# A change to a kernel

A Trainium2 kernel in Tile for eight cores. Each change is traced through the code before it is run; then its result is given, and at the end why.

## The inputs

From the reference program:

~~~python
kernel_name = 'mk_vit_tower_cls_d1_tok_img256_r4_7a7680'
~~~

The reference program's inputs, by name, type and shape, before any split over the cores:

~~~text
x: bfloat16 [8, 64, 64, 64]
cls_tok: bfloat16 [1, 1, 64]
L0_tok_conv1_w: bfloat16 [16, 64]
L0_tok_conv1_b: bfloat16 [16]
L0_tok_bn_gamma: bfloat16 [16]
L0_tok_bn_beta: bfloat16 [16]
L0_tok_bn_mean: bfloat16 [16]
L0_tok_bn_var: bfloat16 [16]
L0_tok_conv2_w: bfloat16 [9, 16]
L0_tok_conv2_b: bfloat16 [9]
L0_attn_W_Q: bfloat16 [64, 64]
L0_attn_W_K: bfloat16 [64, 64]
L0_attn_W_V: bfloat16 [64, 64]
L0_ffn_attention_mask: bfloat16 [8, 1, 1, 1024]
L0_ffn_wr: bfloat16 [64, 1]
L0_ffn_br: bfloat16 [1]
L0_ffn_w1: bfloat16 [64, 256]
L0_ffn_b1: bfloat16 [256]
L0_ffn_w2: bfloat16 [256, 64]
L0_ffn_b2: bfloat16 [64]
~~~

## The kernel

This version passes the check below. Parts that the changes do not touch are left out, as marked.

~~~python
import numpy as np
import ml_dtypes
from concourse import bass, mybir
from concourse.libnrt import (
    get_dma_mask_from_physical,
    logical_to_physical_core_id,
    PhysicalAddress,
)
BF = mybir.dt.bfloat16
F32 = mybir.dt.float32
ACT = mybir.ActivationFunctionType
ALU = mybir.AluOpType
AX = mybir.AxisListType
bf16 = ml_dtypes.bfloat16
GAMMA = 0.96875
EPS = 1e-5
KSEL = 2047
T = 16
ROUNDS = 4
C0 = (-6.25, -4.5, -3.0, -2.0, -1.25, -0.75, -0.375, -0.125, 0.125, 0.375, 0.75, 1.25, 2.0, 3.0, 4.5, 6.25)
def input_shard_spec():
    return {"x": (("core_a", "core_b", "hbm"), None, None, None)}
def _tables():
    d = np.arange(0, 64, 2, dtype=np.float64)
    inv = 1.0 / 10000.0 ** (d / 64)
    base = (d + 0.4 * 64) / (1.4 * 64)
    a = GAMMA * base ** (1.0 / 512.0)
    t = np.arange(4096)
    n = t + 1.0
    p = (t % 128) + 1.0
    ang = (n[None, :].astype(np.float32) * inv[:, None].astype(np.float32)).astype(np.float64)
    co, si = np.cos(ang), np.sin(ang)
    fq = a[:, None] ** (p[None, :] - 64.0)
    fk = 1.0 / fq
    sgn = np.array([-1.0, 1.0])
    def expand(tab, f, signed):
        v = tab * f
        out = np.empty((64, 4096))
        out[0::2] = v * (sgn[0] if signed else 1.0)
        out[1::2] = v * (sgn[1] if signed else 1.0)
        o5 = out.reshape(64, 4, 2, 512)
        return np.concatenate([o5[:, :, 0].reshape(64, 2048), o5[:, :, 1].reshape(64, 2048)], axis=0)
    tabs = np.stack([expand(co, fq, 0), expand(si, fq, 1), expand(co, fk, 0), expand(si, fk, 1)], axis=1)
    aa = np.repeat(a, 2)
    aa = np.concatenate([aa, aa])
    return tabs.astype(bf16), (aa ** 128).astype(np.float32), (aa ** 64).astype(np.float32)
def _consts():
    idn = np.eye(128)
    shm = np.zeros((128, 128))
    shp = np.zeros((128, 128))
    for b in (0, 64):
        for w in range(64):
            if w - 1 >= 0:
                shm[b + w - 1, b + w] = 1.0
            if w + 1 < 64:
                shp[b + w + 1, b + w] = 1.0
    c64 = np.eye(64) - 1.0 / 64
    cblk = np.zeros((128, 128))
    cblk[:64, :64] = c64
    cblk[64:, 64:] = c64
    cdup = np.zeros((128, 128))
    cdup[:64, :64] = c64
    cdup[:64, 64:] = c64
    tri = np.triu(np.ones((128, 128)))
    ones = np.ones((128, 128))
    blk = np.zeros((128, 128))
    blk[:64, :64] = 1.0 / 64
    blk[64:, 64:] = 1.0 / 64
    mg = np.zeros((128, 8))
    mg[np.arange(128), np.arange(128) // 16] = 1.0
    rsel = np.zeros((128, 128))
    rsel[np.arange(128) % 16, np.arange(128)] = 1.0
    sel = np.zeros((128, 2, 4, 8, 2))
    for c in range(64):
        for hh in range(2):
            sel[2 * c + hh, (c // 8) % 2, c // 16, c % 8, hh] = 1.0
    mhh = np.zeros((128, 2))
    mhh[0::2, 0] = 1.0
    mhh[1::2, 1] = 1.0
    first = [idn, rsel, sel.reshape(128, 128), mg, mhh]
    rest = [shm, shp, cblk, cdup, tri, ones, blk]
    return np.concatenate(first, axis=1).astype(bf16), np.concatenate(rest, axis=1).astype(bf16)
def kernel(tc, ins, outs):
    nc = tc.nc
    out = outs[0]
    tabs_np, a128_np, a64_np = _tables()
    tabs_np = tabs_np.reshape(128, 4, 4, 512).transpose(2, 0, 1, 3).reshape(4, 128, 2048)
    ca_np, cb_np = _consts()
    edges = np.array((-8.25,) + C0 + (8.25,))
# ... lines 90 to 92 left out
    sd_c = np.zeros((128, 2 * nsd))
# ... lines 94 to 96 left out
    oneh_c = np.zeros((128, T))
    oneh_c[np.arange(128), rep_] = 1.0
    scal_c = np.concatenate(
        [
            (np.array(C0)[rep_] + 8.25)[:, None],
            np.tile(width[:-1], (128, 1)),
            np.tile(width[1:] - width[:-1], (128, 1)),
            width[0] * sd_c,
        ],
        axis=1,
    )
    smallf = np.concatenate([a128_np[:, None], a64_np[:, None], oneh_c, sd_c, scal_c], axis=1).astype(np.float32)
    nsmall = smallf.shape[1]
    nscal = scal_c.shape[1]
    d_tabs = nc.inline_tensor(np.ascontiguousarray(tabs_np), name="tabs")
    d_ca = nc.inline_tensor(ca_np, name="ca")
    d_cb = nc.inline_tensor(cb_np, name="cb")
    d_smf = nc.inline_tensor(smallf, name="smf")
    import contextlib
    with contextlib.ExitStack() as es:
        P = es.enter_context(tc.tile_pool(name="main", bufs=1))
        PR = es.enter_context(tc.tile_pool(name="rot", bufs=3))
        PSA = es.enter_context(tc.psum_pool(name="psa", bufs=4))
        PSB = es.enter_context(tc.psum_pool(name="psb", bufs=3))
        PSC = es.enter_context(tc.psum_pool(name="psc", bufs=1))
        def bankA(name, shape=(128, 512), dt=F32):
            return PSA.tile(list(shape), dt, tag="A", name=name)
        def bankB(name, shape=(128, 512), dt=F32):
            return PSB.tile(list(shape), dt, tag="B", name=name)
        def bankC(name, shape=(128, 512), dt=F32):
            return PSC.tile(list(shape), dt, tag="C", name=name)
        recv = P.tile([128, 4, 8, 2, 256], BF, name="recv")
        recvc = P.tile([1, 8, 64], BF, name="recvc")
        x = ins["x"]
        nc.scalar.preload_act_table_set("natural_log_exp_and_others")
        xc = P.tile([128, 32, 64], BF, name="xc", tag="xc")
        ca = P.tile([128, ca_np.shape[1]], BF, name="ca")
        cb_ = P.tile([128, cb_np.shape[1]], BF, name="cb_")
        w1raw = P.tile([16, 64], BF, name="w1raw")
        vecs = P.tile([16, 5], BF, name="vecs")
        w2raw = P.tile([9, 16], BF, name="w2raw")
        b2k = P.tile([128, 9], BF, name="b2k")
        smf = P.tile([128, nsmall], F32, name="smf")
        wall = P.tile([64, 192], BF, name="wall")
        wf1 = P.tile([64, 256], BF, name="wf1")
        wf2 = P.tile([128, 2, 64], BF, name="wf2")
        tabs = P.tile([128, 4, 4, 512], BF, name="tabs", tag="t16")
        c0b = P.tile([1, 64], BF, name="c0b")
        wr = P.tile([64, 1], BF, name="wr")
        br = P.tile([128, 1], BF, name="br")
        b1f = P.tile([128, 2], BF, name="b1f")
        b2row = P.tile([1, 8, 64], BF, name="b2row")
        b2f = b2row[:, 0]
        nc.gpsimd.dma_start(out=smf[:], in_=d_smf[:])
        nc.sync.dma_start(out=w1raw[:], in_=ins["L0_tok_conv1_w"][:])
        nc.scalar.dma_start(out=ca[:], in_=d_ca[:])
        for a in range(2):
            nc.sync.dma_start(
                out=xc[:, 16 * a : 16 * a + 16].rearrange("p r w -> p (r w)"),
                in_=x[0].rearrange("c (a r) w -> (c a) (r w)", a=2)[:, 1024 * a : 1024 * a + 1024],
            )
        for i, nme in enumerate(["bn_var", "bn_gamma", "bn_mean", "conv1_b", "bn_beta"]):
            eng = nc.gpsimd if i < 3 else nc.sync
            eng.dma_start(out=vecs[:, i : i + 1], in_=ins["L0_tok_" + nme][:].unsqueeze(1))
        nc.sync.dma_start(out=w2raw[:], in_=ins["L0_tok_conv2_w"][:])
        nc.gpsimd.dma_start(out=b2k[:], in_=ins["L0_tok_conv2_b"][:].partition_broadcast(128))
        nc.sync.dma_start(out=cb_[:], in_=d_cb[:])
        for i, nme in enumerate(["W_Q", "W_K", "W_V"]):
            nc.sync.dma_start(out=wall[:, 64 * i : 64 * i + 64], in_=ins["L0_attn_" + nme][:])
        nc.gpsimd.dma_start(out=c0b[:], in_=ins["cls_tok"][0])
        nc.sync.dma_start(out=tabs[:, 0], in_=d_tabs[0].rearrange("p (a c) -> p a c", a=4))
        nc.sync.dma_start(out=tabs[:, 1], in_=d_tabs[1].rearrange("p (a c) -> p a c", a=4))
        nc.sync.dma_start(out=wf1[:], in_=ins["L0_ffn_w1"][:])
        nc.sync.dma_start(out=wf2[:], in_=ins["L0_ffn_w2"][:].rearrange("(a p) d -> p a d", p=128))
        nc.sync.dma_start(out=tabs[:, 2], in_=d_tabs[2].rearrange("p (a c) -> p a c", a=4))
        nc.sync.dma_start(out=tabs[:, 3], in_=d_tabs[3].rearrange("p (a c) -> p a c", a=4))
        nc.gpsimd.dma_start(out=wr[:], in_=ins["L0_ffn_wr"][:])
        nc.gpsimd.dma_start(out=br[:], in_=ins["L0_ffn_br"][:].partition_broadcast(128))
        nc.gpsimd.dma_start(out=b1f[:], in_=ins["L0_ffn_b1"][:].rearrange("(a p) -> p a", p=128))
        nc.gpsimd.dma_start(out=b2row[:], in_=ins["L0_ffn_b2"][:].unsqueeze(0).unsqueeze(0).to_broadcast([1, 8, 64]))
        a128 = smf[:, 0:1]
        a64 = smf[:, 1:2]
        oneh = smf[:, 2 : 2 + T]
        sd_k = smf[:, 2 + T : 2 + T + 2 * nsd]
        scal_k = smf[:, 2 + T + 2 * nsd :]
        idn = ca[:, 0:128]
        rsel = ca[0:16, 128:256]
        sel = ca[:, 256:384].rearrange("p (k n) -> p k n", k=2)
        mg = ca[:, 384:392]
        mhh = ca[:, 392:394]
        shm = cb_[:, 0:128]
        shp = cb_[:, 128:256]
        cblk = cb_[:, 256:384]
        cdup = cb_[0:64, 384:512]
        tri = cb_[:, 512:640]
        ones = cb_[:, 640:768]
        blk = cb_[:, 768:896]
        shift = {0: shm, 1: idn, 2: shp}
        zw = P.tile([128, 512], BF, name="zw")
        nc.vector.memset(zw[:], 0.0)
        for i in range(6):
            wu = bankA("warm")
            nc.tensor.matmul(wu[:], lhsT=zw[:, 0:128], rhs=zw[:], start=True, stop=True)
        epst = P.tile([128, 1], F32, name="epst")
        nc.vector.memset(epst[:], EPS)
        w1pad = P.tile([128, 4, 144], BF, name="w1pad")
        nc.vector.memset(w1pad[:], 0.0)
        y = P.tile([128, 8, 66], BF, name="y")
        nc.vector.memset(y[:, :, 0:1], 0.0)
        nc.vector.memset(y[:, :, 65:66], 0.0)
        xt = P.tile([128, 32, 66], BF, name="xt")
        nc.vector.memset(xt[:, :, 0:1], 0.0)
        nc.vector.memset(xt[:, :, 65:66], 0.0)
        wblk = P.tile([128, 5, 128], BF, name="wblk")
        nc.vector.memset(wblk[:], 0.0)
        vpad = P.tile([128, 16, 2, 128], BF, name="vpad")
        nc.vector.memset(vpad[:, :, 0, 64:128], 0.0)
        nc.vector.memset(vpad[:, :, 1, 0:64], 0.0)
        w1f = P.tile([128, 2, 256], BF, name="w1f")
        nc.vector.memset(w1f[:], 0.0)
        wrb = P.tile([128, 2], BF, name="wrb")
        nc.vector.memset(wrb[:], 0.0)
        wgt = P.tile([128, 33], F32, name="wgt")
        nc.vector.memset(wgt[:, 32:33], -3.0e38)
        wrg = P.tile([128, 640], BF, name="wrg")
        nc.vector.memset(wrg[:], 0.0)
        dec = P.tile([128, 64, 9], F32, name="dec")
        nc.vector.memset(dec[:], 1.0)
        w1d = P.tile([16, 64, 2], BF, name="w1d")
        nc.vector.tensor_copy(w1d[:], w1raw[:].unsqueeze(2).to_broadcast([16, 64, 2]))
        pt = bankB("w1t", [128, 128])
        nc.tensor.matmul(pt[:, 0:16], lhsT=w1d[:].rearrange("p a b -> p (a b)"), rhs=rsel[:, 0:16], start=True, stop=True)
        for hh in range(2):
            nc.vector.tensor_tensor(
                w1pad[:, :, 64 * hh : 64 * hh + 16],
                pt[:, 0:16].unsqueeze(1).to_broadcast([128, 4, 16]),
                mhh[:, hh : hh + 1].unsqueeze(2).to_broadcast([128, 4, 16]),
                ALU.mult,
            )
        pv = bankB("pv", [128, 5])
        nc.tensor.matmul(pv[:], lhsT=rsel, rhs=vecs[:], start=True, stop=True)
        vec = P.tile([128, 5], F32, name="vec")
        nc.vector.tensor_copy(vec[:], pv[:])
        bsc = P.tile([128, 2], F32, name="bsc")
        nc.scalar.activation(bsc[:, 0:1], vec[:, 0:1], ACT.Ln, bias=epst[:])
        nc.scalar.activation(bsc[:, 0:1], bsc[:, 0:1], ACT.Exp, scale=-0.5)
        nc.vector.tensor_mul(bsc[:, 0:1], bsc[:, 0:1], vec[:, 1:2])
        nc.vector.tensor_sub(bsc[:, 1:2], vec[:, 3:4], vec[:, 2:3])
        nc.vector.scalar_tensor_tensor(bsc[:, 1:2], bsc[:, 1:2], bsc[:, 0:1], vec[:, 4:5], ALU.mult, ALU.add)
        w2rep = P.tile([9, 8, 16], BF, name="w2rep")
        nc.vector.tensor_copy(w2rep[:], w2raw[:].unsqueeze(1).to_broadcast([9, 8, 16]))
        p2 = bankB("p2", [128, 9])
        nc.tensor.matmul(p2[:], lhsT=w2rep[:].rearrange("p a b -> p (a b)"), rhs=idn[0:9, 0:9], start=True, stop=True)
        w2blk = P.tile([128, 3, 8, 3], BF, name="w2blk")
        for dj in range(3):
            nc.vector.tensor_tensor(
                w2blk[:, dj],
                p2[:].rearrange("p (di dj) -> p dj di", dj=3)[:, dj].unsqueeze(1).to_broadcast([128, 8, 3]),
                mg.unsqueeze(2).to_broadcast([128, 8, 3]),
                ALU.mult,
            )
        yp = bankA("yp")
        def conv1(g4):
            nc.tensor.matmul(
                yp[:],
                lhsT=w1pad[:].rearrange("p a b -> p (a b)")[:, 128 * g4 : 128 * g4 + 128],
                rhs=xc[:, 8 * g4 : 8 * g4 + 8].rearrange("p a b -> p (a b)"),
                start=(g4 == 0),
                stop=(g4 == 3),
            )
        def xtrans(rg):
            xp = bankB("xp%d" % rg)
            for k in range(2):
                for r in range(8):
                    nc.tensor.matmul(
                        xp[64 * k : 64 * k + 64, 64 * r : 64 * r + 64],
                        lhsT=xc[:, 8 * rg + r],
                        rhs=sel[:, k],
                        start=True,
                        stop=True,
                    )
            o = xt[:, :, 1:65].rearrange("p c (a r) -> p r c a", a=2)[:, 8 * rg : 8 * rg + 8]
            i_ = xp[:].rearrange("p (r c a) -> p r c a", c=32, a=2)
            for a in range(2):
                (nc.scalar.copy if a else nc.vector.tensor_copy)(o[:, :, :, a], i_[:, :, :, a])
        conv1(0)
        conv1(1)
        conv1(2)
        conv1(3)
        nc.scalar.activation(
            y[:, :, 1:65], yp[:].rearrange("p (j w) -> p j w", w=64), ACT.Relu, bias=bsc[:, 1:2], scale=bsc[:, 0:1]
        )
        for rg in range(4):
            xtrans(rg)
        pw = bankB("pw")
        nc.tensor.matmul(pw[:, 0:192], lhsT=cdup, rhs=wall[:], start=True, stop=True)
        for half in range(2):
            rs = slice(64 * half, 64 * half + 64)
            nc.scalar.copy(wblk[rs, 0:5:2, rs], pw[rs, 0:192].rearrange("p (a c) -> p a c", a=3))
            o = wblk[rs, 1:4:2, rs].rearrange("p a (i two) -> p a i two", two=2)
            i_ = pw[rs, 0:128].rearrange("p (a i two) -> p a i two", a=2, two=2)
            nc.vector.tensor_copy(o[:, :, :, 0], i_[:, :, :, 1])
            nc.vector.tensor_copy(o[:, :, :, 1], i_[:, :, :, 0])
        wd = P.tile([128, 3, 3, 64], BF, name="wd")
        for dj in range(3):
            wdp = bankB("wdp%d" % dj)
            for k in range(2):
                for j in range(8):
# ... lines 305 to 317 left out
        step0 = P.tile([128, 1], F32, name="step0")
        off = P.tile([128, 1], F32, name="off")
        brmoff = P.tile([128, 1], F32, name="brmoff")
        scal = P.tile([128, nscal], F32, name="scal")
# ... lines 322 to 324 left out
        sd0 = scal[:, 1 + 2 * T :]
        def prep_ffn():
            pf = bankB("pf")
            nc.tensor.matmul(pf[:, 0:256], lhsT=cdup, rhs=wf1[:], start=True, stop=True)
            nc.tensor.matmul(pf[:, 256:257], lhsT=cdup, rhs=wr[:], start=True, stop=True)
            nc.tensor.matmul(pf[:, 257:258], lhsT=wr[:].to_broadcast([64, 128]), rhs=wr[:], start=True, stop=True)
            for half in range(2):
                rs = slice(64 * half, 64 * half + 64)
                nc.scalar.copy(w1f[rs, half], pf[rs, 0:256])
                nc.vector.tensor_copy(wrb[rs, half : half + 1], pf[rs, 256:257])
            nc.vector.tensor_scalar(step0[:], pf[:, 257:258], 1e-30, None, ALU.max)
            nc.scalar.activation(step0[:], step0[:], ACT.Ln)
            nc.scalar.activation(step0[:], step0[:], ACT.Exp, scale=0.5)
            nc.vector.tensor_scalar(scal[:], scal_k, step0[:], None, ALU.mult)
            nc.vector.tensor_scalar(off[:], step0[:], 8.25, None, ALU.mult)
            nc.vector.tensor_tensor(brmoff[:], br[:], off[:], ALU.subtract)
            g = wrg[:].rearrange("p (b c) -> p b c", b=4)
            for k in range(2):
                rs = slice(64 * k, 64 * k + 64)
                nc.vector.tensor_copy(
                    g[rs, :, 16 * k : 16 * k + 16], pf[rs, 256:257].unsqueeze(1).to_broadcast([64, 4, 16])
                )
        us = [P.tile([128, 64, 9], F32, name="us%d" % b) for b in range(4)]
        S = [P.tile([128, 64, 9], BF, name="S%d" % b) for b in range(4)]
        def row_norm(src, name):
            st = P.tile([1, 6], F32, name=name + "_st")
            mv = P.tile([1, 2], F32, name=name + "_mv")
            nc.vector.bn_stats(st[:], src)
            nc.vector.bn_aggr(mv[:], st[:])
            sd = P.tile([1, 1], F32, name=name + "_sd")
            nc.scalar.activation(sd[:], mv[:, 1:2], ACT.Ln, bias=epst[0:1, :])
            nc.scalar.activation(sd[:], sd[:], ACT.Exp, scale=-0.5)
            o = P.tile([1, 64], F32, name=name + "_n")
            nc.vector.tensor_scalar(o[:], src, mv[:, 0:1], sd[:], ALU.subtract, ALU.mult)
            ob = P.tile([1, 64], BF, name=name + "_nb")
            nc.scalar.copy(ob[:], o[:])
            pT = bankB(name + "_T", [64, 1])
            nc.tensor.matmul(pT[:], lhsT=ob[:], rhs=ones[0:1, 0:1], start=True, stop=True)
            oT = P.tile([64, 1], BF, name=name + "_nT")
            nc.vector.tensor_copy(oT[:], pT[:])
            return o, oT
        cls = {}
        def cls_attn():
            nc.vector.tensor_scalar(dec[:], dec[:], a128, None, ALU.mult)
            nc.vector.memset(dec[:, :, 0:1], 0.0)
            c0 = P.tile([1, 64], F32, name="c0")
            nc.vector.scalar_tensor_tensor(c0[:], y[0:1, 0, 1:65], 0.0, c0b[:], ALU.mult, ALU.add)
            yield
            _, cnT = row_norm(c0[:], "ln1c")
            yield
            pq = bankB("pq", [1, 192])
            nc.tensor.matmul(pq[:], lhsT=cnT[:], rhs=wall[:], start=True, stop=True)
            qkv0 = P.tile([1, 192], F32, name="qkv0")
            nc.vector.tensor_copy(qkv0[:], pq[:])
            yield
            kk0 = P.tile([1, 2, 64], BF, name="kk0")
            nc.scalar.copy(kk0[:], qkv0[:, 64:128].unsqueeze(1).to_broadcast([1, 2, 64]))
            v0b = P.tile([1, 64], BF, name="v0b")
            nc.scalar.copy(v0b[:], qkv0[:, 128:192])
            ps0 = bankB("ps0", [128, 64])
            nc.tensor.matmul(ps0[:], lhsT=kk0[:].rearrange("p a b -> p (a b)"), rhs=v0b[:], start=True, stop=True)
            nc.vector.tensor_scalar(us[0][:, :, 0], ps0[:], a64, None, ALU.mult)
            qk = P.tile([1, 64], F32, name="qk")
            dot = P.tile([1, 1], F32, name="dot")
            nc.vector.tensor_mul(qk[:], qkv0[:, 0:64], qkv0[:, 64:128])
            nc.vector.reduce_sum(dot[:], qk[:], axis=AX.X)
            yield
            h1c = P.tile([1, 64], F32, name="h1c")
            nc.vector.scalar_tensor_tensor(h1c[:], qkv0[:, 128:192], dot[:], c0[:], ALU.mult, ALU.add)
            h2c, h2cT = row_norm(h1c[:], "ln2c")
            yield
            ac = P.tile([1, 64], F32, name="ac")
            nc.vector.tensor_add(ac[:], h1c[:], h2c[:])
            wc = bankB("wc", [128, 1])
            nc.tensor.matmul(wc[0:16], lhsT=h2cT[:].to_broadcast([64, 16]), rhs=wr[:], start=True, stop=True)
            nc.vector.tensor_scalar(urow[0:16, 512:513], wc[0:16], off[0:16, :], None, ALU.add)
            nc.vector.tensor_copy(wgt[0:1, 32:33], urow[0:1, 512:513])
            cls["h2cT"], cls["ac"] = h2cT, ac
            yield
        hT = P.tile([128, 2048], BF, name="hT")
        hn = P.tile([128, 2048], BF, name="hn")
        Q = P.tile([128, 2048], BF, name="Q")
        K = P.tile([128, 2048], BF, name="K")
        ktok = P.tile([128, 16, 128], BF, name="ktok")
        sT = P.tile([128, 16, 2, 128], BF, name="sT")
        h1T = P.tile([128, 2048], BF, name="h1T")
        z = P.tile([128, 2048], BF, name="z")
        A = P.tile([128, 4, 2, 4, 64], BF, name="A")
        last_sd = []
        urow = P.tile([128, 513], F32, name="urow")
        nc.gpsimd.memset(urow[:, 512:513], -3.0e38)
        wrow = bankC("wrow")
        def zj(t, b, j):
            return t[:, 512 * b : 512 * b + 512].rearrange("p (q j) -> p j q", j=4)[:, j]
        ONPOOL = {0: [(0, 1)], 1: [(0, 1), (1, 1), (2, 1)], 2: [(0, 1), (1, 1), (2, 1), (0, 0)], 3: [(0, 1), (1, 1), (2, 1), (0, 0), (0, 2)]}
        ALLK = [(dj, di) for dj in range(3) for di in (0, 2, 1)]
        ORDER = {b: [k for k in ALLK if k not in ONPOOL[b]] + ONPOOL[b] for b in range(4)}
        pks = {}
        def prods(b, pool):
            for dj, di in ORDER[b]:
                if ((dj, di) in ONPOOL[b]) != pool:
                    continue
                pk = PR.tile([128, 8, 64], BF, tag="pkp" if pool else "pk", name="pk", bufs=13 if pool else 10)
                src = xt[:, 8 * b : 8 * b + 8, di : di + 64]
                eng = nc.gpsimd if pool else nc.vector
                eng.tensor_tensor(pk[:], src, wd[:, di, dj].unsqueeze(1).to_broadcast([128, 8, 64]), ALU.mult)
                pks[b, dj, di] = pk
        for b in range(4):
            prods(b, pool=True)
        def block(b):
# ... lines 435 to 449 left out
            def rstd(src):
                cp = bankB("lnc")
                nc.tensor.matmul(cp[:], lhsT=cblk, rhs=src[:, cb], start=True, stop=True)
                sq = PR.tile([128, 512], BF, tag="sq", name="sq")
# ... lines 454 to 457 left out
                sd = PR.tile([128, 512], BF, tag="sd", name="sd")
                lv = PR.tile([128, 512], F32, tag="lv", name="lv")
# ... lines 460 to 466 left out
            for which, dst in ((1, K), (0, Q)):
                t1 = PR.tile([128, 512], BF, tag="t1", name="t1")
                t2 = PR.tile([128, 512], BF, tag="t2", name="t2")
# ... lines 470 to 485 left out
            for i in range(4):
                cs = slice((i0 + i) * 128, (i0 + i) * 128 + 128)
                nc.tensor.transpose(kp[:, 128 * i : 128 * i + 128], K[:, cs], idn)
            nc.scalar.copy(ktok[:, i0 : i0 + 4].rearrange("p a b -> p (a b)"), kp[:])
            yield
            for half in range(2):
                rs = slice(64 * half, 64 * half + 64)
                sp = bankA("sp")
                for i in range(4):
                    cs = slice((i0 + i) * 128, (i0 + i) * 128 + 128)
                    nc.tensor.matmul(sp[:, 128 * i : 128 * i + 128], lhsT=K[rs, cs], rhs=Q[rs, cs], start=True, stop=True)
                nc.vector.tensor_tensor(
                    sT[:, i0 : i0 + 4, half],
                    sp[:].rearrange("p (i n) -> p i n", n=128),
                    tri.unsqueeze(1).to_broadcast([128, 4, 128]),
                    ALU.mult,
                )
            yield
            up = bankB("up")
            for half in range(2):
                for dd in range(2):
                    for i in range(4):
                        j = 4 * half + i
                        nc.tensor.matmul(
                            up[64 * dd : 64 * dd + 64, 64 * j : 64 * j + 64],
                            lhsT=ktok[:, i0 + i, 64 * half : 64 * half + 64],
                            rhs=vpad[:, i0 + i, half, 64 * half : 64 * half + 64],
                            start=True,
                            stop=True,
                        )
            nc.scalar.activation(
                us[b][:, :, 1:9].rearrange("p v j -> p j v"), up[:].rearrange("p (j v) -> p j v", v=64), ACT.Copy, scale=a128
            )
            nc.vector.tensor_tensor_scan(
                S[b][:].rearrange("p a b -> p (a b)"),
                dec[:].rearrange("p a b -> p (a b)"),
                us[b][:].rearrange("p a b -> p (a b)"),
                0.0,
                ALU.mult,
                ALU.add,
            )
            if b < 3:
                nc.scalar.copy(us[b + 1][:, :, 0], S[b][:, :, 8])
            yield
            op = bankA("op")
            nc.tensor.matmul(op[:], lhsT=idn, rhs=hT[:, cb], start=True, stop=False)
            for i in range(4):
                cs = slice(128 * i, 128 * i + 128)
                nc.tensor.matmul(op[:, cs], lhsT=vpad[:, i0 + i, 0], rhs=sT[:, i0 + i, 0], start=False, stop=False)
                nc.tensor.matmul(op[:, cs], lhsT=vpad[:, i0 + i, 1], rhs=sT[:, i0 + i, 1], start=False, stop=False)
            for half in range(2):
                rs = slice(64 * half, 64 * half + 64)
                for i in range(4):
                    cs = slice(128 * i, 128 * i + 128)
                    gs = slice((i0 + i) * 128, (i0 + i) * 128 + 128)
                    nc.tensor.matmul(
                        op[rs, cs], lhsT=S[b][rs, :, 4 * half + i], rhs=Q[rs, gs], start=False, stop=(i == 3)
                    )
            nc.scalar.copy(h1T[:, cb], op[:])
            yield
            sd = yield from rstd(h1T)
            last_sd.append(sd)
            nc.vector.tensor_tensor(z[:, cb], h1T[:, cb], sd[:], ALU.mult)
# ... lines 549 to 557 left out
            for j in range(4):
                o_ = ap_[:, 128 * j : 128 * j + 128]
                nc.tensor.matmul(o_, lhsT=zj(h1T, b, j), rhs=idn, start=True, stop=False)
                nc.tensor.matmul(o_, lhsT=zj(z, b, j), rhs=cblk, start=False, stop=True)
            nc.scalar.copy(
                A[:, b].rearrange("p k j w -> p j k w"), ap_[:].rearrange("p (j k w) -> p j k w", k=2, w=64)
            )
            yield
        def pre():
            prep_ffn()
            yield
            yield from cls_attn()
        SKEW = 2
        live = {}
# ... lines 572 to 589 left out
        G = P.tile([128, 2, 2, 4, 4, 128], BF, name="G", tag="t16")
        O = P.tile([128, 4, 2, 4, 64], BF, name="O", tag="xc")
        oc = P.tile([1, 64], BF, name="oc")
        mw = P.tile([128, 33], F32, name="mw")
        wful = P.tile([128, 33], F32, name="wful")
        nc.gpsimd.tensor_scalar(wful[:], wgt[:], brmoff[:], None, ALU.add)
        b1 = P.tile([128, 2], F32, name="b1")
        nc.vector.scalar_tensor_tensor(b1[:], last_sd[-1][:, 0:2], 0.0, b1f[:], ALU.mult, ALU.add)
        nc.scalar.activation(urow[:, 0:512], wrow[:], ACT.Identity, bias=off[:])
        def search():
            def count(r):
                cm = PR.tile([128, 513], BF, tag="cm", name="cm")
                cnt = PR.tile([128, 1], F32, tag="cnt", name="cnt")
                if r == 0:
                    nc.vector.tensor_scalar(cm[:], urow[:], D0, None, ALU.is_ge, ALU.add, accum_out=cnt[:])
                else:
                    nc.vector.scalar_tensor_tensor(
                        cm[:], urow[:], acc, E.to_broadcast([128, 513]), ALU.subtract, ALU.is_ge, accum_out=cnt[:]
                    )
                cp = bankC("cp", [128, T])
                nc.tensor.matmul(cp[:], lhsT=cnt[:].to_broadcast([128, 128]), rhs=oneh, start=True, stop=True)
                return cp
            def gated(cp, row, name):
                ge = PR.tile([128, T], F32, tag="ge", name="ge")
                a = P.tile([128, 1], F32, name=name)
                nc.vector.scalar_tensor_tensor(ge[:], cp[:], float(KSEL), row, ALU.is_ge, ALU.mult, accum_out=a[:])
                return a[:]
# ... lines 617 to 620 left out
            sd = P.tile([128, 2 * nsd], F32, name="sdt")
            nc.vector.scalar_tensor_tensor(sd[:], sd_k, wid, sd0, ALU.mult, ALU.add)
            E = sd[:, 0:1]
            lo = None
            for r in range(1, ROUNDS):
# ... lines 626 to 628 left out
                else:
                    l2 = P.tile([128, 1], F32, name="lo_%d" % r)
                    nc.vector.tensor_add(l2[:], lo, acc)
                    lo = l2[:]
                if r < nsd:
                    e2 = P.tile([128, 1], F32, name="E_%d" % r)
                    nc.vector.tensor_add(e2[:], lo, sd[:, r : r + 1])
                    E = e2[:]
                acc = gated(cp, sd[:, nsd + r - 1 : nsd + r].to_broadcast([128, T]), "acc%d" % r)
                yield
            mk = P.tile([128, 33], F32, name="mk")
# ... lines 640 to 642 left out
        yps = []
        def fps(b):
            for half in range(2):
                for hh in range(2):
# ... lines 647 to 660 left out
                yield
        def ys(b):
            yp2 = bankA("yp2")
            nc.tensor.matmul(
                yp2[:], lhsT=ones[0:1, :], rhs=b2row[:].rearrange("p a b -> p (a b)"), start=True, stop=False
            )
            for half in range(2):
                for j in range(4):
                    o_ = yp2[:, 256 * half + 64 * j : 256 * half + 64 * j + 64]
                    nc.tensor.matmul(o_, lhsT=G[:, 0, half, b, j], rhs=wf2[:, 0], start=False, stop=False)
                    nc.tensor.matmul(o_, lhsT=G[:, 1, half, b, j], rhs=wf2[:, 1], start=False, stop=(half == 1 and j == 3))
            yps.append(yp2)
        def ffn():
# ... lines 674 to 683 left out
            gc = P.tile([128, 2], BF, name="gc")
# ... lines 685 to 698 left out
        PIECES = [(0, 0, 1), (0, 1, 2), (1, 0, 2), (2, 0, 2), (3, 0, 2)]
        for b, k0, k1 in PIECES:
            nk = k1 - k0
            y4 = PR.tile([128, 2, 4, 64], BF, tag="y4", name="y4")
# ... lines 703 to 712 left out
        yc = P.tile([1, 64], F32, name="yc")
        nc.vector.tensor_tensor(yc[:], cls["pyc"][:], b2f, ALU.add)
        nc.vector.scalar_tensor_tensor(oc[:], yc[:], mw[0:1, 32:33], cls["ac"][:], ALU.mult, ALU.add)
        def rows(r0, r1, b, k):
            lo_ = 1 + 1024 * b + 512 * k
            return out[r0:r1, lo_ : lo_ + 512, :].rearrange("r (q j) w -> q r (j w)", j=4)
        NP = len(PIECES)
        shared = [recv[:, b] for b in range(4)] + [recvc[:]]
        with tc.collective(replica_groups=[list(range(8))], shared_outs=shared, sems=NP) as cc:
            for arm in tc.SwitchCoreId([mybir.EngineType.Pool, mybir.EngineType.SP], n=256):
# ... lines 723 to 726 left out
                if rank == 0:
                    cc.wait_entry_barrier(synchronizes=[])
                    tot = sum(bin(m).count("1") for m in masks[1:])
                    for n, (b, k0, k1) in enumerate(PIECES):
# ... lines 731 to 737 left out
                        acq = [recv[:, b, :, k] for k in range(k0, k1)] + ([recvc[:]] if last else [])
                        cc.wait_inc(cc.sems[n], tot + (7 if last else 0), acquire=acq)
                        for k in range(k0, k1):
                            nc.sync.dma_start(out=rows(1, 8, b, k), in_=recv[:, b, 1:8, k])
# ... lines 742 to 758 left out
~~~

## The check

Each version is built for the chip and then run in the instruction-level simulator with its race detector on. The run must end, and the outputs must be finite and agree with the reference within bounds. A version can fail by a data race, a semaphore race, a deadlock, NaN or inf, wrong values, a read of memory that it has not written, or a refusal by the build. The simulator fills memory that was never written with NaN and refuses most reads of bytes that still belong to an earlier tile. Tile gives a tile its slot at its first write; tiles of one tag take their slots in the order in which the code first writes them, while other ready work may be reordered; a deadlock over slots is found when the kernel is built.

## Change 1, to the kernel above

~~~diff
--- before.py
+++ after.py
@@ -27,10 +27,9 @@
     a = GAMMA * base ** (1.0 / 512.0)
     t = np.arange(4096)
     n = t + 1.0
-    p = (t % 128) + 1.0
     ang = (n[None, :].astype(np.float32) * inv[:, None].astype(np.float32)).astype(np.float64)
     co, si = np.cos(ang), np.sin(ang)
-    fq = a[:, None] ** (p[None, :] - 64.0)
+    fq = a[:, None] ** (t[None, :] % 1024 + 1.0 - 64.0)
     fk = 1.0 / fq
     sgn = np.array([-1.0, 1.0])
     def expand(tab, f, signed):
@@ -43,7 +42,7 @@
     tabs = np.stack([expand(co, fq, 0), expand(si, fq, 1), expand(co, fk, 0), expand(si, fk, 1)], axis=1)
     aa = np.repeat(a, 2)
     aa = np.concatenate([aa, aa])
-    return tabs.astype(bf16), (aa ** 128).astype(np.float32), (aa ** 64).astype(np.float32)
+    return tabs.astype(bf16), (aa ** 1024).astype(np.float32), (aa ** 64).astype(np.float32)
 def _consts():
     idn = np.eye(128)
     shm = np.zeros((128, 128))
@@ -61,7 +60,8 @@
     cdup = np.zeros((128, 128))
     cdup[:64, :64] = c64
     cdup[:64, 64:] = c64
-    tri = np.triu(np.ones((128, 128)))
+    tri = np.zeros((128, 128))
+    tri[:, :64] = np.tile(np.triu(np.ones((64, 64))), (2, 1))
     ones = np.ones((128, 128))
     blk = np.zeros((128, 128))
     blk[:64, :64] = 1.0 / 64
@@ -83,7 +83,7 @@
 def kernel(tc, ins, outs):
     nc = tc.nc
     out = outs[0]
-    tabs_np, a128_np, a64_np = _tables()
+    tabs_np, a1k_np, a64_np = _tables()
     tabs_np = tabs_np.reshape(128, 4, 4, 512).transpose(2, 0, 1, 3).reshape(4, 128, 2048)
     ca_np, cb_np = _consts()
     edges = np.array((-8.25,) + C0 + (8.25,))
@@ -105,7 +105,7 @@
         ],
         axis=1,
     )
-    smallf = np.concatenate([a128_np[:, None], a64_np[:, None], oneh_c, sd_c, scal_c], axis=1).astype(np.float32)
+    smallf = np.concatenate([a1k_np[:, None], a64_np[:, None], oneh_c, sd_c, scal_c], axis=1).astype(np.float32)
     nsmall = smallf.shape[1]
     nscal = scal_c.shape[1]
     d_tabs = nc.inline_tensor(np.ascontiguousarray(tabs_np), name="tabs")
@@ -147,7 +147,6 @@
         b1f = P.tile([128, 2], BF, name="b1f")
         b2row = P.tile([1, 8, 64], BF, name="b2row")
         b2f = b2row[:, 0]
-        nc.gpsimd.dma_start(out=smf[:], in_=d_smf[:])
         nc.sync.dma_start(out=w1raw[:], in_=ins["L0_tok_conv1_w"][:])
         nc.scalar.dma_start(out=ca[:], in_=d_ca[:])
         for a in range(2):
@@ -163,6 +162,7 @@
         nc.sync.dma_start(out=cb_[:], in_=d_cb[:])
         for i, nme in enumerate(["W_Q", "W_K", "W_V"]):
             nc.sync.dma_start(out=wall[:, 64 * i : 64 * i + 64], in_=ins["L0_attn_" + nme][:])
+        nc.gpsimd.dma_start(out=smf[:], in_=d_smf[:])
         nc.gpsimd.dma_start(out=c0b[:], in_=ins["cls_tok"][0])
         nc.sync.dma_start(out=tabs[:, 0], in_=d_tabs[0].rearrange("p (a c) -> p a c", a=4))
         nc.sync.dma_start(out=tabs[:, 1], in_=d_tabs[1].rearrange("p (a c) -> p a c", a=4))
@@ -174,7 +174,7 @@
         nc.gpsimd.dma_start(out=br[:], in_=ins["L0_ffn_br"][:].partition_broadcast(128))
         nc.gpsimd.dma_start(out=b1f[:], in_=ins["L0_ffn_b1"][:].rearrange("(a p) -> p a", p=128))
         nc.gpsimd.dma_start(out=b2row[:], in_=ins["L0_ffn_b2"][:].unsqueeze(0).unsqueeze(0).to_broadcast([1, 8, 64]))
-        a128 = smf[:, 0:1]
+        a1k = smf[:, 0:1]
         a64 = smf[:, 1:2]
         oneh = smf[:, 2 : 2 + T]
         sd_k = smf[:, 2 + T : 2 + T + 2 * nsd]
@@ -188,13 +188,13 @@
         shp = cb_[:, 128:256]
         cblk = cb_[:, 256:384]
         cdup = cb_[0:64, 384:512]
-        tri = cb_[:, 512:640]
+        tri = cb_[:, 512:576]
         ones = cb_[:, 640:768]
         blk = cb_[:, 768:896]
         shift = {0: shm, 1: idn, 2: shp}
         zw = P.tile([128, 512], BF, name="zw")
         nc.vector.memset(zw[:], 0.0)
-        for i in range(6):
+        for i in range(7):
             wu = bankA("warm")
             nc.tensor.matmul(wu[:], lhsT=zw[:, 0:128], rhs=zw[:], start=True, stop=True)
         epst = P.tile([128, 1], F32, name="epst")
@@ -207,6 +207,17 @@
         xt = P.tile([128, 32, 66], BF, name="xt")
         nc.vector.memset(xt[:, :, 0:1], 0.0)
         nc.vector.memset(xt[:, :, 65:66], 0.0)
+        w1d = P.tile([16, 64, 2], BF, name="w1d")
+        nc.vector.tensor_copy(w1d[:], w1raw[:].unsqueeze(2).to_broadcast([16, 64, 2]))
+        pt = bankB("w1t", [128, 128])
+        nc.tensor.matmul(pt[:, 0:16], lhsT=w1d[:].rearrange("p a b -> p (a b)"), rhs=rsel[:, 0:16], start=True, stop=True)
+        for hh in range(2):
+            nc.vector.tensor_tensor(
+                w1pad[:, :, 64 * hh : 64 * hh + 16],
+                pt[:, 0:16].unsqueeze(1).to_broadcast([128, 4, 16]),
+                mhh[:, hh : hh + 1].unsqueeze(2).to_broadcast([128, 4, 16]),
+                ALU.mult,
+            )
         wblk = P.tile([128, 5, 128], BF, name="wblk")
         nc.vector.memset(wblk[:], 0.0)
         vpad = P.tile([128, 16, 2, 128], BF, name="vpad")
@@ -220,19 +231,34 @@
         nc.vector.memset(wgt[:, 32:33], -3.0e38)
         wrg = P.tile([128, 640], BF, name="wrg")
         nc.vector.memset(wrg[:], 0.0)
-        dec = P.tile([128, 64, 9], F32, name="dec")
-        nc.vector.memset(dec[:], 1.0)
-        w1d = P.tile([16, 64, 2], BF, name="w1d")
-        nc.vector.tensor_copy(w1d[:], w1raw[:].unsqueeze(2).to_broadcast([16, 64, 2]))
-        pt = bankB("w1t", [128, 128])
-        nc.tensor.matmul(pt[:, 0:16], lhsT=w1d[:].rearrange("p a b -> p (a b)"), rhs=rsel[:, 0:16], start=True, stop=True)
-        for hh in range(2):
-            nc.vector.tensor_tensor(
-                w1pad[:, :, 64 * hh : 64 * hh + 16],
-                pt[:, 0:16].unsqueeze(1).to_broadcast([128, 4, 16]),
-                mhh[:, hh : hh + 1].unsqueeze(2).to_broadcast([128, 4, 16]),
-                ALU.mult,
-            )
+        yp = bankA("yp")
+        def conv1(g4):
+            nc.tensor.matmul(
+                yp[:],
+                lhsT=w1pad[:].rearrange("p a b -> p (a b)")[:, 128 * g4 : 128 * g4 + 128],
+                rhs=xc[:, 8 * g4 : 8 * g4 + 8].rearrange("p a b -> p (a b)"),
+                start=(g4 == 0),
+                stop=(g4 == 3),
+            )
+        def xtrans(rg):
+            xp = (bankB if rg < 2 else bankA)("xp%d" % rg)
+            for k in range(2):
+                for r in range(8):
+                    nc.tensor.matmul(
+                        xp[64 * k : 64 * k + 64, 64 * r : 64 * r + 64],
+                        lhsT=xc[:, 8 * rg + r],
+                        rhs=sel[:, k],
+                        start=True,
+                        stop=True,
+                    )
+            o = xt[:, :, 1:65].rearrange("p c (a r) -> p r c a", a=2)[:, 8 * rg : 8 * rg + 8]
+            i_ = xp[:].rearrange("p (r c a) -> p r c a", c=32, a=2)
+            for a in range(2):
+                (nc.scalar.copy if a else nc.vector.tensor_copy)(o[:, :, :, a], i_[:, :, :, a])
+        xtrans(0)
+        xtrans(1)
+        for g4 in range(4):
+            conv1(g4)
         pv = bankB("pv", [128, 5])
         nc.tensor.matmul(pv[:], lhsT=rsel, rhs=vecs[:], start=True, stop=True)
         vec = P.tile([128, 5], F32, name="vec")
@@ -240,8 +266,8 @@
         bsc = P.tile([128, 2], F32, name="bsc")
         nc.scalar.activation(bsc[:, 0:1], vec[:, 0:1], ACT.Ln, bias=epst[:])
         nc.scalar.activation(bsc[:, 0:1], bsc[:, 0:1], ACT.Exp, scale=-0.5)
+        nc.vector.tensor_sub(bsc[:, 1:2], vec[:, 3:4], vec[:, 2:3])
         nc.vector.tensor_mul(bsc[:, 0:1], bsc[:, 0:1], vec[:, 1:2])
-        nc.vector.tensor_sub(bsc[:, 1:2], vec[:, 3:4], vec[:, 2:3])
         nc.vector.scalar_tensor_tensor(bsc[:, 1:2], bsc[:, 1:2], bsc[:, 0:1], vec[:, 4:5], ALU.mult, ALU.add)
         w2rep = P.tile([9, 8, 16], BF, name="w2rep")
         nc.vector.tensor_copy(w2rep[:], w2raw[:].unsqueeze(1).to_broadcast([9, 8, 16]))
@@ -255,48 +281,21 @@
                 mg.unsqueeze(2).to_broadcast([128, 8, 3]),
                 ALU.mult,
             )
-        yp = bankA("yp")
-        def conv1(g4):
-            nc.tensor.matmul(
-                yp[:],
-                lhsT=w1pad[:].rearrange("p a b -> p (a b)")[:, 128 * g4 : 128 * g4 + 128],
-                rhs=xc[:, 8 * g4 : 8 * g4 + 8].rearrange("p a b -> p (a b)"),
-                start=(g4 == 0),
-                stop=(g4 == 3),
-            )
-        def xtrans(rg):
-            xp = bankB("xp%d" % rg)
-            for k in range(2):
-                for r in range(8):
-                    nc.tensor.matmul(
-                        xp[64 * k : 64 * k + 64, 64 * r : 64 * r + 64],
-                        lhsT=xc[:, 8 * rg + r],
-                        rhs=sel[:, k],
-                        start=True,
-                        stop=True,
-                    )
-            o = xt[:, :, 1:65].rearrange("p c (a r) -> p r c a", a=2)[:, 8 * rg : 8 * rg + 8]
-            i_ = xp[:].rearrange("p (r c a) -> p r c a", c=32, a=2)
-            for a in range(2):
-                (nc.scalar.copy if a else nc.vector.tensor_copy)(o[:, :, :, a], i_[:, :, :, a])
-        conv1(0)
-        conv1(1)
-        conv1(2)
-        conv1(3)
         nc.scalar.activation(
             y[:, :, 1:65], yp[:].rearrange("p (j w) -> p j w", w=64), ACT.Relu, bias=bsc[:, 1:2], scale=bsc[:, 0:1]
         )
-        for rg in range(4):
-            xtrans(rg)
-        pw = bankB("pw")
-        nc.tensor.matmul(pw[:, 0:192], lhsT=cdup, rhs=wall[:], start=True, stop=True)
-        for half in range(2):
-            rs = slice(64 * half, 64 * half + 64)
-            nc.scalar.copy(wblk[rs, 0:5:2, rs], pw[rs, 0:192].rearrange("p (a c) -> p a c", a=3))
-            o = wblk[rs, 1:4:2, rs].rearrange("p a (i two) -> p a i two", two=2)
-            i_ = pw[rs, 0:128].rearrange("p (a i two) -> p a i two", a=2, two=2)
-            nc.vector.tensor_copy(o[:, :, :, 0], i_[:, :, :, 1])
-            nc.vector.tensor_copy(o[:, :, :, 1], i_[:, :, :, 0])
+        xtrans(2)
+        xtrans(3)
+        def prep_attn():
+            pw = bankB("pw")
+            nc.tensor.matmul(pw[:, 0:192], lhsT=cdup, rhs=wall[:], start=True, stop=True)
+            for half in range(2):
+                rs = slice(64 * half, 64 * half + 64)
+                nc.scalar.copy(wblk[rs, 0:5:2, rs], pw[rs, 0:192].rearrange("p (a c) -> p a c", a=3))
+                o = wblk[rs, 1:4:2, rs].rearrange("p a (i two) -> p a i two", two=2)
+                i_ = pw[rs, 0:128].rearrange("p (a i two) -> p a i two", a=2, two=2)
+                nc.vector.tensor_copy(o[:, :, :, 0], i_[:, :, :, 1])
+                nc.vector.tensor_copy(o[:, :, :, 1], i_[:, :, :, 0])
         wd = P.tile([128, 3, 3, 64], BF, name="wd")
         for dj in range(3):
             wdp = bankB("wdp%d" % dj)
@@ -344,8 +343,8 @@
                 nc.vector.tensor_copy(
                     g[rs, :, 16 * k : 16 * k + 16], pf[rs, 256:257].unsqueeze(1).to_broadcast([64, 4, 16])
                 )
-        us = [P.tile([128, 64, 9], F32, name="us%d" % b) for b in range(4)]
-        S = [P.tile([128, 64, 9], BF, name="S%d" % b) for b in range(4)]
+        S = [P.tile([128, 5, 64], BF, name="S%d" % b) for b in range(4)]
+        cin = [P.tile([128, 64], BF, name="cin%d" % b) for b in range(4)]
         def row_norm(src, name):
             st = P.tile([1, 6], F32, name=name + "_st")
             mv = P.tile([1, 2], F32, name=name + "_mv")
@@ -365,8 +364,6 @@
             return o, oT
         cls = {}
         def cls_attn():
-            nc.vector.tensor_scalar(dec[:], dec[:], a128, None, ALU.mult)
-            nc.vector.memset(dec[:, :, 0:1], 0.0)
             c0 = P.tile([1, 64], F32, name="c0")
             nc.vector.scalar_tensor_tensor(c0[:], y[0:1, 0, 1:65], 0.0, c0b[:], ALU.mult, ALU.add)
             yield
@@ -383,7 +380,7 @@
             nc.scalar.copy(v0b[:], qkv0[:, 128:192])
             ps0 = bankB("ps0", [128, 64])
             nc.tensor.matmul(ps0[:], lhsT=kk0[:].rearrange("p a b -> p (a b)"), rhs=v0b[:], start=True, stop=True)
-            nc.vector.tensor_scalar(us[0][:, :, 0], ps0[:], a64, None, ALU.mult)
+            nc.vector.tensor_scalar(cin[0][:], ps0[:], a64, None, ALU.mult)
             qk = P.tile([1, 64], F32, name="qk")
             dot = P.tile([1, 1], F32, name="dot")
             nc.vector.tensor_mul(qk[:], qkv0[:, 0:64], qkv0[:, 64:128])
@@ -400,13 +397,14 @@
             nc.vector.tensor_scalar(urow[0:16, 512:513], wc[0:16], off[0:16, :], None, ALU.add)
             nc.vector.tensor_copy(wgt[0:1, 32:33], urow[0:1, 512:513])
             cls["h2cT"], cls["ac"] = h2cT, ac
+            nc.gpsimd.tensor_copy(recvc[:, 0], ac[:])
             yield
         hT = P.tile([128, 2048], BF, name="hT")
         hn = P.tile([128, 2048], BF, name="hn")
         Q = P.tile([128, 2048], BF, name="Q")
         K = P.tile([128, 2048], BF, name="K")
         ktok = P.tile([128, 16, 128], BF, name="ktok")
-        sT = P.tile([128, 16, 2, 128], BF, name="sT")
+        sT = P.tile([128, 16, 2, 2, 64], BF, name="sT")
         h1T = P.tile([128, 2048], BF, name="h1T")
         z = P.tile([128, 2048], BF, name="z")
         A = P.tile([128, 4, 2, 4, 64], BF, name="A")
@@ -488,58 +486,77 @@
                 nc.tensor.transpose(kp[:, 128 * i : 128 * i + 128], K[:, cs], idn)
             nc.scalar.copy(ktok[:, i0 : i0 + 4].rearrange("p a b -> p (a b)"), kp[:])
             yield
-            for half in range(2):
-                rs = slice(64 * half, 64 * half + 64)
-                sp = bankA("sp")
-                for i in range(4):
-                    cs = slice((i0 + i) * 128, (i0 + i) * 128 + 128)
-                    nc.tensor.matmul(sp[:, 128 * i : 128 * i + 128], lhsT=K[rs, cs], rhs=Q[rs, cs], start=True, stop=True)
-                nc.vector.tensor_tensor(
-                    sT[:, i0 : i0 + 4, half],
-                    sp[:].rearrange("p (i n) -> p i n", n=128),
-                    tri.unsqueeze(1).to_broadcast([128, 4, 128]),
-                    ALU.mult,
-                )
+            spd = bankA("spd")
+            spo = bankA("spo")
+            for i in range(4):
+                c0 = (i0 + i) * 128
+                for half in range(2):
+                    rs = slice(64 * half, 64 * half + 64)
+                    cs = slice(64 * (2 * i + half), 64 * (2 * i + half) + 64)
+                    nc.tensor.matmul(spd[0:64, cs], lhsT=K[rs, c0 : c0 + 64], rhs=Q[rs, c0 : c0 + 64], start=True, stop=True)
+                    nc.tensor.matmul(
+                        spd[64:128, cs], lhsT=K[rs, c0 + 64 : c0 + 128], rhs=Q[rs, c0 + 64 : c0 + 128], start=True, stop=True
+                    )
+                    nc.tensor.matmul(
+                        spo[0:64, cs], lhsT=K[rs, c0 : c0 + 64], rhs=Q[rs, c0 + 64 : c0 + 128], start=True, stop=True
+                    )
+            nc.vector.tensor_tensor(
+                sT[:, i0 : i0 + 4, :, 0].rearrange("p i h n -> p (i h) n"),
+                spd[:].rearrange("p (i n) -> p i n", n=64),
+                tri.unsqueeze(1).to_broadcast([128, 8, 64]),
+                ALU.mult,
+            )
+            nc.scalar.copy(
+                sT[0:64, i0 : i0 + 4, :, 1].rearrange("p i h n -> p (i h) n"), spo[0:64].rearrange("p (i n) -> p i n", n=64)
+            )
             yield
             up = bankB("up")
-            for half in range(2):
+            nc.tensor.matmul(
+                up[:, 0:320].rearrange("p (n v) -> p n v", v=64),
+                lhsT=idn,
+                rhs=cin[b][:].unsqueeze(1).to_broadcast([128, 5, 64]),
+                start=True,
+                stop=False,
+            )
+            for c in range(8):
+                half, i = c // 4, c % 4
                 for dd in range(2):
-                    for i in range(4):
-                        j = 4 * half + i
-                        nc.tensor.matmul(
-                            up[64 * dd : 64 * dd + 64, 64 * j : 64 * j + 64],
-                            lhsT=ktok[:, i0 + i, 64 * half : 64 * half + 64],
-                            rhs=vpad[:, i0 + i, half, 64 * half : 64 * half + 64],
-                            start=True,
-                            stop=True,
-                        )
-            nc.scalar.activation(
-                us[b][:, :, 1:9].rearrange("p v j -> p j v"), up[:].rearrange("p (j v) -> p j v", v=64), ACT.Copy, scale=a128
-            )
-            nc.vector.tensor_tensor_scan(
-                S[b][:].rearrange("p a b -> p (a b)"),
-                dec[:].rearrange("p a b -> p (a b)"),
-                us[b][:].rearrange("p a b -> p (a b)"),
-                0.0,
-                ALU.mult,
-                ALU.add,
-            )
+                    lo_ = min(4, c + 1) if dd == 0 else max(0, c - 3)
+                    n = 5 - lo_
+                    nc.tensor.matmul(
+                        up[64 * dd : 64 * dd + 64, 64 * lo_ : 320].rearrange("p (n v) -> p n v", v=64),
+                        lhsT=ktok[:, i0 + i, 64 * half : 64 * half + 64],
+                        rhs=vpad[:, i0 + i, half, 64 * half : 64 * half + 64].unsqueeze(1).to_broadcast([128, n, 64]),
+                        start=False,
+                        stop=(c == 7),
+                    )
             if b < 3:
-                nc.scalar.copy(us[b + 1][:, :, 0], S[b][:, :, 8])
+                nc.scalar.activation(cin[b + 1][:], up[:, 256:320], ACT.Copy, scale=a1k)
+            nc.scalar.copy(S[b][:].rearrange("p a b -> p (a b)"), up[:, 0:320])
             yield
             op = bankA("op")
             nc.tensor.matmul(op[:], lhsT=idn, rhs=hT[:, cb], start=True, stop=False)
             for i in range(4):
                 cs = slice(128 * i, 128 * i + 128)
-                nc.tensor.matmul(op[:, cs], lhsT=vpad[:, i0 + i, 0], rhs=sT[:, i0 + i, 0], start=False, stop=False)
-                nc.tensor.matmul(op[:, cs], lhsT=vpad[:, i0 + i, 1], rhs=sT[:, i0 + i, 1], start=False, stop=False)
+                hs = slice(128 * i + 64, 128 * i + 128)
+                for half in range(2):
+                    nc.tensor.matmul(
+                        op[:, cs].rearrange("p (a n) -> p a n", a=2),
+                        lhsT=vpad[0:64, i0 + i, half],
+                        rhs=sT[0:64, i0 + i, half],
+                        start=False,
+                        stop=False,
+                    )
+                    nc.tensor.matmul(
+                        op[:, hs], lhsT=vpad[64:128, i0 + i, half], rhs=sT[64:128, i0 + i, half, 0], start=False, stop=False
+                    )
             for half in range(2):
                 rs = slice(64 * half, 64 * half + 64)
                 for i in range(4):
                     cs = slice(128 * i, 128 * i + 128)
                     gs = slice((i0 + i) * 128, (i0 + i) * 128 + 128)
                     nc.tensor.matmul(
-                        op[rs, cs], lhsT=S[b][rs, :, 4 * half + i], rhs=Q[rs, gs], start=False, stop=(i == 3)
+                        op[rs, cs], lhsT=S[b][rs, i], rhs=Q[rs, gs], start=False, stop=(i == 3)
                     )
             nc.scalar.copy(h1T[:, cb], op[:])
             yield
@@ -564,6 +581,8 @@
             )
             yield
         def pre():
+            prep_attn()
+            yield
             prep_ffn()
             yield
             yield from cls_attn()
~~~

### Trace

1. Hunks in order.
 - `_tables`: decay period 128 becomes 1024; the returned power becomes `aa ** 1024`.
 - `tri`: 64 columns, two stacked 64×64 triangles. `a128` is renamed `a1k`.
 - `smf` load moves later on the gpsimd queue.
 - Warm matmuls: 6 to 7, tag A.
 - `w1d`, `w1t`, `w1pad`, `yp`, `conv1` and `xtrans` move up; `xp2`, `xp3` go to tag A; `dec` goes.
 - Two `bsc` lines swap.
 - The `pw`/`wblk` work becomes `prep_attn()`, first in `pre()`, with one more yield.
 - `us` goes; `S` becomes [128,5,64]; `cin0..3` are new.
 - `recvc[:, 0]` gets a gpsimd copy of `ac`.
 - Scores go to `spd`/`spo` (tag A), `sT` becomes [128,16,2,2,64], states accumulate in `up`, and `op` uses 64-row operands.

2. Do the tables still fit their formats? The smallest `a` is about 0.96875·(25.6/89.6)^(1/512) = 0.966. At t%1024 = 1023 the exponent is 960, so `fq` is about 5e-15 and `fk` about 2e14; `a**1024` is about 6e-16. All lie far inside bf16 and fp32 range. Relative rounding is unchanged, because K grows per channel as Q shrinks.

3. Is the carry algebra right? A key at p in one block meets a query at p' in the next with weight a^(p'+1024-p) = a^(p'-64)·a^1024·a^(64-p). The line `scale=a1k` supplies the middle factor. The class token has p = 0 and needs a^64, which `cin[0] = ps0 * a64` supplies. `expand` lays 512 tokens in each half, so a block is 1024 tokens and eight chunks of 128, with `half, i = c // 4, c % 4`. This agrees with the period.

4. State indices by hand. For dd=0, `lo_ = min(4, c + 1)`: c=0 adds to 1..4, c=3 to 4, c=7 to 4. Entry i therefore holds chunks before i, and entry 4 holds all eight. For dd=1, `lo_ = max(0, c - 3)`: c=0..3 add to 0..4, c=4 to 1..4, c=7 to 4 only. Entry i holds chunks before i+4, and entry 4 all eight. Columns 256:320 are thus the final state on both halves of the partitions, as `cin[b + 1]` needs. The reads `S[b][rs, i]` take entries 0..3 and fit.

5. Accumulation in `up`. The identity matmul has `start=True` over [128,320]; every later one has `start=False` inside those columns. By the Trainium skill's PSUM page the first clears the bank's bits and sets them on its columns, so each later write adds. 320 fp32 are 1280 bytes, within one 2 KiB bank. Columns 320:512 are not read. The rhs is a zero-step broadcast of n×64 and the output n×64, with n from 1 to 5; shapes agree.

6. Scores. For i=0, half=0: `cs` is 0:64, keys 0..63 by queries 0..63 into `spd[0:64]`, tokens 64..127 into `spd[64:128]`, and keys 0..63 by queries 64..127 into `spo[0:64]`. For i=3, half=1: `cs` is 448:512. Each matmul clears bits but adds nothing later, so data stay. `tri` has key ≤ query in both stacked blocks. Only `spo[0:64]` is read, and all 512 of its columns were written.

7. Is an unwritten part of `sT` read? The strides of i and h are 256 and 128, so `(i h)` merges. Quadrant 1 is written on partitions 0:64 only. The full read is `rhs=sT[0:64, i0 + i, half]`; the other is `sT[64:128, i0 + i, half, 0]`. Both are covered, and keys and queries land at `cs` and `hs` correctly. The key partitions of `vpad` match.

8. Does anything collide inside TensorE? The two `op` matmuls come from rows 0:64 and 64:128 and write the same bank and quadrants one after the other; half 0 and half 1 also share `spd[0:64]`. The Trainium skill's PSUM page says different row tiles may not write a bank at the same time, and that software must order them. The old code gave each half its own `sp` bank, and its `S` matmuls wrote separate partitions. In `spd`, an `spo` matmul stands between two writes of the same quadrants. In `op` nothing stands between. Queue order fixes the sums, but the chip hazard is real, and whether the simulator's detector flags two writes of one engine is not printed. This remains a risk.

9. Are the producers placed early enough? `wblk` is now filled in `prep_attn`, the first step of `pre()`; a block reads it only after its convolution and `rstd`. `cin[0]` comes in the sixth step of `pre()` instead of the fifth. It is read at `up`, after the printed yields of `ktok` and scores and those of `rstd`. The interleaving loop and part of `block` are left out, so no exact count is formed.

10. PSUM slots. `yp`, `xp2`, `xp3` use three of four A slots, and the warm tiles have no readers. `yp` waits only for `bsc`, through `pv` in B, whose earlier B tiles (`w1t`, `xp0`, `xp1`) have readers with ready inputs. `spd` and `spo` together take two of four. No cycle appears.

11. `recvc[:, 0]`: the gpsimd copy reads SBUF `ac` after its write and casts fp32 to bf16, which is legal. Peers deliver inside the later collective, to which `recvc` is a shared output, and the copy precedes the collective in program order.

12. Moved setup. `w1pad`, `xt`, `y` are memset before their fills. `tensor_sub` writes `bsc[:, 1:2]` and the multiply `bsc[:, 0:1]`, so their swap is free. SBUF shrinks. `c0` in `block` is local, separate from that of `cls_attn`. The removed `dec` and `us` have no printed reader.

13. Forecast: arithmetic, coverage and slots hold. The riskiest new access is the pair of row-tile writes to `op`, ordered by TensorE's in-order matmuls yet warned against; next is the later `cin[0]`. A pass is likelier than a reported bank conflict.

Verdict before the run: it passes the check (chance of passing: 69 in 100).

### Result

The version failed with a data race.

~~~text
concourse.bass_interp.WorkerRaceCondition: Worker process crashed during simulation: 1 (exit code 1), 2 (exit code 1), 3 (exit code 1), 4 (exit code 1), 5 (exit code 1), 6 (exit code 1), 7 (exit code 1), 8 (exit code 1)
Worker 1 raised bass_rust.PsumBankConflict: PSUM bank conflict (core 0): PE WRITE(spd_648) and the earlier PE WRITE(spd_648) both use PSUM bank 2, partitions 0-31, and nothing orders them: the earlier instruction is PE instruction #342 and engine PE is only synchronized with PE instructions through #336. PSUM collision: two Tensor Engine matmuls from different row tiles (stationary operands at SBUF partitions 0 and 64, tiling mode 64x64) write the same PSUM bank quadrant (partitions 0-63 and 0-63) without ordering. The PE array runs different row tiles of one tiling mode concurrently; on trn2  [cut]
Prior Instruction I-650 :  PE Matmult wait:S[Pool_88]>=15 out=[dt.float32@spd_648_set:[[512, 64], [1, 64]]] in=[dt.bfloat16@Q_370_set:[[2048, 64], [1, 64]], dt.bfloat16@K_371_set:[[2048, 64], [1, 64]]] start_tensor_calc=True stop_tensor_calc=True tile_size=(64, 64) tile_position=(0, 0) ldweights=False  layer=timed_kernel
Current Instruction I-653 :  PE Matmult out=[dt.float32@spd_648_set+64:[[512, 64], [1, 64]]] in=[dt.bfloat16@Q_370_set+131072:[[2048, 64], [1, 64]], dt.bfloat16@K_371_set+131072:[[2048, 64], [1, 64]]] start_tensor_calc=True stop_tensor_calc=True tile_size=(64, 64) tile_position=(64, 0) ldweights=False  layer=timed_kernel
Prior Instruction Traceback:
File "kernel.py", line 600, in kernel
next(live[b])
File "kernel.py", line 496, in block
nc.tensor.matmul(spd[0:64, cs], lhsT=K[rs, c0 : c0 + 64], rhs=Q[rs, c0 : c0 + 64], start=True, stop=True)
~~~

## Trying a fix

Step 8 found this: half 0 is I-650 (PE #342) at tile position (0, 0), half 1 is I-653 at (64, 0), both writing `spd_648` partitions 0-63; the message is cut after "on trn2". The row-tile pair in `op` needs mending too.

~~~diff
--- before.py
+++ after.py
@@ -406,4 +406,5 @@
         ktok = P.tile([128, 16, 128], BF, name="ktok")
         sT = P.tile([128, 16, 2, 2, 64], BF, name="sT")
+        nc.vector.memset(sT[64:128, :, :, 0], 0.0)
         h1T = P.tile([128, 2048], BF, name="h1T")
         z = P.tile([128, 2048], BF, name="z")
@@ -487,27 +488,33 @@
             nc.scalar.copy(ktok[:, i0 : i0 + 4].rearrange("p a b -> p (a b)"), kp[:])
             yield
-            spd = bankA("spd")
-            spo = bankA("spo")
-            for i in range(4):
-                c0 = (i0 + i) * 128
-                for half in range(2):
-                    rs = slice(64 * half, 64 * half + 64)
-                    cs = slice(64 * (2 * i + half), 64 * (2 * i + half) + 64)
-                    nc.tensor.matmul(spd[0:64, cs], lhsT=K[rs, c0 : c0 + 64], rhs=Q[rs, c0 : c0 + 64], start=True, stop=True)
+            for half in range(2):
+                rs = slice(64 * half, 64 * half + 64)
+                sp = bankA("sp")
+                for i in range(4):
+                    c0 = (i0 + i) * 128
                     nc.tensor.matmul(
-                        spd[64:128, cs], lhsT=K[rs, c0 + 64 : c0 + 128], rhs=Q[rs, c0 + 64 : c0 + 128], start=True, stop=True
+                        sp[0:64, 128 * i : 128 * i + 128],
+                        lhsT=K[rs, c0 : c0 + 64],
+                        rhs=Q[rs, c0 : c0 + 128],
+                        start=True,
+                        stop=True,
                     )
                     nc.tensor.matmul(
-                        spo[0:64, cs], lhsT=K[rs, c0 : c0 + 64], rhs=Q[rs, c0 + 64 : c0 + 128], start=True, stop=True
-                    )
-            nc.vector.tensor_tensor(
-                sT[:, i0 : i0 + 4, :, 0].rearrange("p i h n -> p (i h) n"),
-                spd[:].rearrange("p (i n) -> p i n", n=64),
-                tri.unsqueeze(1).to_broadcast([128, 8, 64]),
-                ALU.mult,
-            )
-            nc.scalar.copy(
-                sT[0:64, i0 : i0 + 4, :, 1].rearrange("p i h n -> p (i h) n"), spo[0:64].rearrange("p (i n) -> p i n", n=64)
-            )
+                        sp[64:128, 128 * i + 64 : 128 * i + 128],
+                        lhsT=K[rs, c0 + 64 : c0 + 128],
+                        rhs=Q[rs, c0 + 64 : c0 + 128],
+                        start=True,
+                        stop=True,
+                    )
+                s4 = sp[:].rearrange("p (i a n) -> p i a n", a=2, n=64)
+                for a in range(2):
+                    ks = slice(64 * a, 64 * a + 64)
+                    nc.vector.tensor_tensor(
+                        sT[ks, i0 : i0 + 4, half, a],
+                        s4[ks, :, a],
+                        tri[ks, :].unsqueeze(1).to_broadcast([64, 4, 64]),
+                        ALU.mult,
+                    )
+                nc.scalar.copy(sT[0:64, i0 : i0 + 4, half, 1], s4[0:64, :, 1])
             yield
             up = bankB("up")
@@ -539,15 +546,11 @@
             for i in range(4):
                 cs = slice(128 * i, 128 * i + 128)
-                hs = slice(128 * i + 64, 128 * i + 128)
                 for half in range(2):
                     nc.tensor.matmul(
                         op[:, cs].rearrange("p (a n) -> p a n", a=2),
-                        lhsT=vpad[0:64, i0 + i, half],
-                        rhs=sT[0:64, i0 + i, half],
+                        lhsT=vpad[:, i0 + i, half],
+                        rhs=sT[:, i0 + i, half],
                         start=False,
                         stop=False,
-                    )
-                    nc.tensor.matmul(
-                        op[:, hs], lhsT=vpad[64:128, i0 + i, half], rhs=sT[64:128, i0 + i, half, 0], start=False, stop=False
                     )
             for half in range(2):
~~~

Each `sp` bank receives one row tile, and `op` takes full-row `vpad` operands, then `S` writes to separate partitions. The zeroed quarter of `sT` covers late keys against early queries; the rest is written before use. Tag A still opens two score tiles per block. New risks are three evacuations per bank on two engines, which Tile orders, and a second fault in left-out lines or in the later `cin[0]` that the first crash hid. Chance of passing: 80 in 100.

The patched version passed the check.

The run confirms that the reported conflict is gone and that no other fault stops the patched version; it was not run on a chip. The patch cures the fault, since `sp` holds one row tile per bank. It gives up the 64-row `op` matmuls, the separate `spo` bank and the single masked evacuation of both halves. The `op` hunk was not tested alone, so its part is not proven by the run.

## Why change 1 failed

The Trainium skill's PSUM page gives the deciding rule: different row tiles may not write one bank at the same time, and software must order them. Its measurement, like the message, is for writes to the same 32-partition quadrants of the bank; the two reported writes have disjoint columns, and that does not help. At four or more fp32 columns per matmul the page gives error 1004, and the two reported matmuls write 64 each. Before the change, a separate `sp` bank for each half and 128-row `vpad` operands in `op` kept to the rule.

The trace in hindsight. Step 8 found the place and the rule, then let it go: "Queue order fixes the sums, but the chip hazard is real", and left it as "a risk". Queue order does not fix the sums. Such writes were measured to raise error 1004 at these widths and to give silently wrong sums at one or two columns, and Tile puts no order beyond the queue's between two TensorE writes to one bank of one tile. The check fails a version by a data race, and the run reports this bank conflict as one, so two unordered writes already decided the verdict.

Step 8 also took comfort that "In `spd`, an `spo` matmul stands between two writes of the same quadrants". The `spo` matmul in between is not a wait and orders nothing here. Step 13 then weighed the hazard as less likely than a pass and called it ordered by in-order matmuls. It also named only the writes to `op`, while the first conflict reported is in `spd`. Neither step named `spd[64:128]` and `spo[0:64]`, which half 0 and half 1 also write from different row tiles.

Step 6 closed the scores on data alone, without asking which row tile each half used.

The `S` matmuls on `op[rs, cs]` also use two row tiles, but `rs` puts them in different quadrants; they stand in the passing kernel and in the patched version.

To carry over, for matmuls of one tiling mode: when a change packs matmuls whose stationary operands start at different SBUF partitions, such as 0 and 64, into one PSUM tile, check whether they write the same bank and quadrants; program order on TensorE and disjoint columns do not order them.
